# A change to a kernel

A Trainium2 kernel in raw Bass. Each change is traced through the code before it is run; then its result is given, and at the end why.

## The inputs

From the reference program:

~~~python
kernel_name = 'mk_seq_postln_d2_jaxref_r8_29ec37'
~~~

The reference program's inputs, by name, type and shape:

~~~text
L0_attn_resid_pre: float32 [8, 256, 128]
L0_attn_W_Q: float32 [16, 128, 64]
L0_attn_b_Q: float32 [16, 64]
L0_attn_W_K: float32 [16, 128, 64]
L0_attn_b_K: float32 [16, 64]
L0_attn_W_V: float32 [16, 128, 64]
L0_attn_b_V: float32 [16, 64]
L0_attn_W_O: float32 [16, 64, 128]
L0_attn_b_O: float32 [128]
L0_attn_ln1_w: float32 [128]
L0_attn_ln1_b: float32 [128]
L0_attn_ln2_w: float32 [128]
L0_attn_ln2_b: float32 [128]
L0_ffn_Wr: float32 [128, 16]
L0_ffn_br: float32 [16]
L0_ffn_W1: float32 [16, 128, 256]
L0_ffn_b1: float32 [16, 256]
L0_ffn_W2: float32 [16, 256, 128]
L0_ffn_b2: float32 [16, 128]
L1_attn_W1: float32 [1, 128]
L1_attn_b1: float32 [128]
L1_attn_W2: float32 [256, 128]
L1_ffn_wqkv: float32 [2, 128, 1536]
L1_ffn_q_scale: float32 [2, 64]
L1_ffn_k_scale: float32 [2, 64]
L1_ffn_wo: float32 [2, 512, 128]
L1_ffn_ln_g: float32 [2, 128]
L1_ffn_ln_b: float32 [2, 128]
L1_ffn_w1: float32 [2, 128, 682]
L1_ffn_b1: float32 [2, 682]
L1_ffn_w2: float32 [2, 341, 128]
L1_ffn_b2: float32 [2, 128]
~~~

## The kernel

This version passes the check below. Parts that the changes do not touch are left out, as marked.

~~~python
import concourse.bass as bass
from concourse import mybir
from contextlib import ExitStack
F32 = mybir.dt.float32
BF16 = mybir.dt.bfloat16
I32 = mybir.dt.int32
ALU = mybir.AluOpType
ACT = mybir.ActivationFunctionType
AX = mybir.AxisListType
P = 128
D = 128
B, S = 8, 256
TB = S // P
NT = B * TB
CH = 4
NC = NT // CH
EPS = 1e-5
H0, DH = 16, 64
PAIRS0 = H0 // 2
SLOTS = B * PAIRS0
# ... lines 21 to 26 stand in the diff
HID = 341
FCH = [(0, 128), (128, 128), (256, HID - 256)]
SCRATCH = 11264
NEG = -1e30
R_BQ, R_BK, R_BV, R_BO, R_LN1W, R_LN1B, R_CB1 = 0, 8, 16, 24, 25, 26, 27
R_B1, R_LV = 28, 60
LV = 8
FREE = 1
def build_program(nc, A, out):
    with ExitStack() as ctx:
        def sb(name, shape, dt=F32):
            return ctx.enter_context(nc.sbuf_tensor(name, shape, dt))
        def sem(name):
            return ctx.enter_context(nc.semaphore(name))
        psum = ctx.enter_context(nc.psum_tensor("psum", [P, 8, 512], F32))
        def bank(k):
            return psum[:, k, :]
        ident = sb("ident", [P, P])
        identb = sb("identb", [P, P], BF16)
        causal = sb("causal", [P, P])
        band0 = sb("band0", [P, 2, P], BF16)
        band1 = sb("band1", [P, 2, 192], BF16)
        shift = sb("shift", [P, P])
# ... lines 50 to 55 stand in the diff
        bo_all = sb("bo_all", [P, D])
        w_qkv0 = sb("w_qkv0", [P, PAIRS0, WCOLS])
        w_o0 = sb("w_o0", [P, PAIRS0, D])
        ln2w = sb("ln2w", [P, D])
        ln2b = sb("ln2b", [P, D])
        w_r = sb("w_r", [P, NE])
        br = sb("br", [P, NE])
        b2e = sb("b2e", [NE, D])
        w1c = sb("w1c", [P, D])
        w2c = sb("w2c", [P, 2, D])
        wqkv1 = sb("wqkv1", [P, 3 * INNER])
        wo1 = sb("wo1", [P, PAIRS1, D])
        wf1 = sb("wf1", [P, 2 * HID])
        wf2 = sb("wf2", [P, 3, D])
# ... lines 70 to 74 left out
        stream = sb("stream", [P, 3 * NT, D])
        x3 = stream[:, 0:NT, :]
        acc = stream[:, NT:2 * NT, :]
        x0 = stream[:, 2 * NT:3 * NT, :]
        x5 = x0
        big = sb("big", [P, SLOTS * S])
# ... lines 81 to 88 left out
        def carve(which, dims, dt=F32):
# ... lines 90 to 96 left out
        def from_big(*dims):
            return carve(0, dims)
        def from_scratch(*dims):
            return carve(1, dims)
        xT = sb("xT", [P, NT * P])
        comb = sb("comb", [P, NT, NE])
# ... lines 103 to 106 left out
        x_in = sem("x_in")
        w_in = sem("w_in")
        rows_zero = sem("rows_zero")
        rows_in = [sem(f"rows_in{i}") for i in range(2)]
        qkv_in, wo_in, bias_in = sem("qkv_in"), sem("wo_in"), sem("bias_in")
        const_ready = sem("const_ready")
        vec_ps = sem("vec_ps")
        vec_ready = sem("vec_ready")
        bo_ps = sem("bo_ps")
        phase_done = sem("phase_done")
# ... lines 117 to 123 left out
        a_var, a_rstd, a_xn, a_tr, a_xt = (sem(f"a_{n}") for n in ("var", "rstd", "xn", "tr", "xt"))
        xn = x3
        bv_wide = acc[:, 0:PAIRS0, :]
        bv_ready = sem("bv_ready")
        bo_ready = sem("bo_ready")
# ... lines 129 to 131 left out
        kZ = [from_scratch(2, S) for i in range(2)]
        vS = [from_scratch(TB, P) for i in range(2)]
        pr = [from_scratch(TB, 2, S) for i in range(2)]
        pt = [from_scratch(TB * S) for i in range(2)]
        mx = from_scratch(4)
# ... lines 137 to 142 stand in the diff
                                    "pt0", "pt1", "z", "zsb"))
        def score_bank(s, t):
            return bank(2 * s + t)
        def slot_live(g):
            return not isinstance(g, int) or 0 <= g < SLOTS
        def later(count):
            return not isinstance(count, int) or count > 0
        def run_slots(eng, slot):
            full = (2, SLOTS - 4)
            for g in range(-3, full[0]):
                slot(g, g % 2, g // 2)
            with eng.Fori(0, (full[1] - full[0]) // 2) as i:
                for s in range(2):
                    slot(i * 2 + (full[0] + s), s, i + full[0] // 2)
            for g in range(full[1], SLOTS):
                slot(g, g % 2, g // 2)
        at[1] = 0
        mid = [from_scratch(CH, D) for i in range(2)]
        uC = [from_scratch(CH, D) for i in range(2)]
        lg = from_scratch(NT, NE)
        ex = from_scratch(NT, NE)
        rmax = from_scratch(NT)
        rsum = from_scratch(NT)
        m8 = from_scratch(NT, 8)
        top2 = from_scratch(NT, 8)
# ... lines 168 to 183 stand in the diff
        x2 = [from_big(TB, D) for _ in range(4)]
        sqj = two(from_big, TB, D)
        ssq = two(from_big, TB)
        mq = two(from_big, TB)
        rn = two(from_big, TB)
        nrm = two(from_big, TB, D)
        xnT = [from_big(2 * S) for _ in range(4)]
        rel = two(from_big, TB * S)
        zb = two(from_big, S)
        az = two(from_big, S)
        sp = two(from_big, S)
        (e_var, e_rstd, e_x2, e_ssq, e_mq, e_rn, e_nrm, e_xnps, e_xn, e_sim, e_rel, e_ctr, e_zb, e_log, e_sp,
         e_o, e_y, e_yvar, e_yrstd, e_x3) = (sem(f"e_{n}") for n in (
# ... lines 197 to 204 left out
        v1 = two(from_big, TB, INNER)
        sq1 = two(from_big, INNER)
        t1 = two(from_big, INNER)
        t2 = two(from_big, INNER)
        qk = [two(from_big, 2 * INNER) for _ in range(2)]
        q1T = two(from_big, PAIRS1, S)
        k1Z = two(from_big, PAIRS1, 2, S)
# ... lines 212 to 231 left out
        (f_xc, f_xT, f_hT, f_qk, f_sq, f_rot, f_add, f_ss, f_rk, f_kn, f_rq, f_rq8, f_vps, f_v, f_tr, f_trs,
         f_s, f_nb, f_e, f_p, f_t, f_pt0, f_pt1, f_z, f_zsb, f_wo, f_xm, f_sh, f_var, f_rstd, f_hn,
         f_h2ps, f_h2, f_g, f_a, f_gl, f_hg, f_w2, f_x, f_zero, f_wqk, f_wv, f_wwo, f_wf1, f_wf2) = (
             sem(f"f_{n}") for n in (
# ... lines 236 to 238 left out
        layer_in = sem("layer_in")
        h_var, h_rstd, h_out = sem("h_var"), sem("h_rstd"), sem("h_out")
# ... lines 241 to 262 left out
        def run_steps(eng, step, after=None):
# ... lines 264 to 276 left out
        out_sem = sem("out_sem")
# ... lines 278 to 280 left out
        def _(sp_):
            sp_.dma_start(x0[:], A["L0_attn_resid_pre"].rearrange("b (t p) d -> p (b t) d", p=P)).then_inc(x_in, 16)
# ... lines 283 to 285 left out
            for r, name in ((R_BQ, "Q"), (R_BK, "K"), (R_BV, "V")):
                sp_.dma_start(vrows[0][r:r + PAIRS0, :], A[f"L0_attn_b_{name}"].rearrange("(a two) k -> a (two k)", two=2)
                              ).then_inc(rows_in[0], 16)
            for j, name in enumerate("QKV"):
                for h in range(2):
                    o = j * P + h * DH
                    sp_.dma_start(w_qkv0[:, :, o:o + DH],
                                  A[f"L0_attn_W_{name}"].rearrange("(a two) d k -> two d a k", two=2)[h]).then_inc(qkv_in, 16)
            sp_.dma_start(w_o0[:], A["L0_attn_W_O"].rearrange("h k d -> (h k) d").rearrange("(a p) d -> p a d", p=P)
                          ).then_inc(wo_in, 16)
            sp_.dma_start(bo_all[:], A["L0_attn_b_O"].partition_broadcast(P)).then_inc(bias_in, 16)
# ... lines 297 to 322 stand in the diff
            sp_.wait_ge(layer_in, 32)
            n_in = [32]
            def second(dst, src_):
                sp_.dma_start(dst, src_).then_inc(layer_in, 16)
                n_in[0] += 16
            for ready in (f_wqk, f_wv, f_wwo, f_wf1, f_wf2):
                sp_.sem_inc(ready, B)
# ... lines 330 to 333 left out
            sp_.sem_inc(f_wqk, B)
# ... lines 335 to 337 left out
            sp_.sem_inc(f_wv, B)
# ... lines 339 to 341 left out
            sp_.sem_inc(f_wwo, B)
            sp_.wait_ge(f_hg, B)
            second(lv[:], vec[:, R_LV + LV:R_LV + 2 * LV])
            layer1_load(second, 1, ("f1",))
            sp_.wait_ge(layer_in, n_in[0])
            sp_.sem_inc(f_wf1, B)
# ... lines 348 to 350 left out
            sp_.sem_inc(f_wf2, B)
# ... lines 352 to 357 left out
        def _(pool):
            pool.memset(mhalf[:], -0.5)
            pool.memset(onecol[:], 1.0)
            pool.memset(ident[:], 0.0)
# ... lines 362 to 367 left out
            pool.affine_select(out=ident[:], in_=ident[:], compare_op=ALU.not_equal, fill=1.0, base=0,
                               pattern=[[-1, P]], channel_multiplier=1)
            pool.affine_select(out=causal[:], in_=causal[:], compare_op=ALU.is_ge, fill=0.0, base=0,
                               pattern=[[-1, P]], channel_multiplier=1)
            pool.affine_select(out=band0[:], in_=band0[:], compare_op=ALU.is_ge, fill=NEG, base=0,
                               pattern=[[0, 2], [-1, P]], channel_multiplier=1)
            pool.affine_select(out=band1[:], in_=band1[:], compare_op=ALU.is_ge, fill=NEG, base=WIN,
                               pattern=[[0, 2], [-1, 192]], channel_multiplier=1)
            pool.affine_select(out=shift[:], in_=shift[:], compare_op=ALU.not_equal, fill=1.0, base=1,
                               pattern=[[-1, P]], channel_multiplier=1)
            pool.affine_select(out=carry[:], in_=carry[:], compare_op=ALU.not_equal, fill=1.0,
                               base=-(P - 1), pattern=[[-1, P]], channel_multiplier=1)
            pool.drain()
            pool.affine_select(out=band0[:], in_=band0[:], compare_op=ALU.is_ge, fill=NEG, base=WIN,
                               pattern=[[0, 2], [1, P]], channel_multiplier=-1)
# ... lines 383 to 388 stand in the diff
                pool.tensor_tensor(rstd[:, c, :], ve[:, c, :], mhalf[:, 0:CH], ALU.pow).then_inc(a_rstd, 1)
            end_phase(pool, 1)
            for s in range(2):
                pool.memset(kZ[s][64:P, 0, :], 0.0)
                pool.memset(kZ[s][0:64, 1, :], 0.0)
            pool.drain().then_inc(b_zero, 1)
            def rows(r, n, src, w=P):
                pool.dma_start(vrows[1][r:r + n, 0:w], src).then_inc(rows_in[1], 16)
            rows(R_B1, NE * KE, A["L0_ffn_b1"].rearrange("e (k p) -> (e k) p", p=P))
            for la in range(LAYERS):
                rows(R_LV + LV * la, 1, A["L1_ffn_ln_g"][la:la + 1, :])
                rows(R_LV + LV * la + 1, 1, A["L1_ffn_ln_b"][la:la + 1, :])
                for half in range(2):
                    for c, (o, w) in enumerate(FCH):
                        rows(R_LV + LV * la + 2 + 3 * half + c, 1,
                             A["L1_ffn_b1"][la:la + 1, half * HID + o:half * HID + o + w], w)
            def load(dst, src):
                pool.dma_start(dst, src).then_inc(w_in, 16)
            load(ln2w[:], A["L0_attn_ln2_w"].partition_broadcast(P))
            load(w_r[:], A["L0_ffn_Wr"])
            load(br[:], A["L0_ffn_br"].partition_broadcast(P))
            load(b2e[:], A["L0_ffn_b2"])
            load(w1c[:], A["L1_attn_W1"].rearrange("a d -> (a d)").partition_broadcast(P))
            load(w2c[:], A["L1_attn_W2"].rearrange("(a p) d -> p a d", p=P))
            load(tab[:], A["tables"].rearrange("j (t p) k -> p j t k", p=P))
            for j, name in enumerate(("q", "k")):
                load(qks[:, j], A[f"L1_ffn_{name}_scale"].rearrange("a b -> (a b)").partition_broadcast(P)
# ... lines 416 to 419 left out
            pool.tensor_tensor(x3, x0, bo_all[:].unsqueeze(1).to_broadcast([P, NT, D]), ALU.add)
            pool.drain()
            pool.tensor_tensor(x0, x0, ln2b[:].unsqueeze(1).to_broadcast([P, NT, D]), ALU.add)
            pool.drain().then_inc(c_x0, 1)
            end_phase(pool, 2)
            pool.memset(top2[:], -1.0)
# ... lines 426 to 429 left out
            for q in range(NC + 1):
                if q < NC:
                    pool.wait_ge(c_mid, q + 1)
                    pool.tensor_tensor(uC[q % 2], mid[q % 2], x0[:, q * CH:(q + 1) * CH, :], ALU.add).then_inc(c_u, 1)
                    pool.wait_ge(c_var, c_count(q, 0))
                    ln_rstd(q, 0)
# ... lines 436 to 445 stand in the diff
                pool.tensor_tensor(rstd[:, b % 2, 0:TB], ve[:, b % 2, 0:TB], mhalf[:, 0:TB], ALU.pow).then_inc(e_rstd, 1)
            def inverse_norm0(b):
                pool.wait_ge(e_mq, b + 1)
                pool.tensor_tensor(rn[b % 2][:], mq[b % 2][:], mhalf[:, 0:TB], ALU.pow).then_inc(e_rn, 1)
# ... lines 450 to 471 left out
            def copy_x(m):
# ... lines 473 to 476 left out
                pool.tensor_copy(xc[:], stream[:, bass.ds(m * TB, TB), :]).then_inc(f_xc, 1)
            def add_rot(m, s, i):
# ... lines 479 to 482 left out
                pool.tensor_tensor(qk[s][t][:, j * INNER:(j + 1) * INNER], t1[i % 2], t2[i % 2],
                                   ALU.add).then_inc(f_add, 1)
# ... lines 485 to 490 left out
            def scale_keys(m, s):
                pool.drain()
                for t in range(TB):
                    kk = qk[s][t][:, INNER:].rearrange("p (h k) -> p h k", h=H1)
                    last = pool.tensor_tensor(kk, kk, rqk[:, t, H1:].unsqueeze(2).to_broadcast([P, H1, DH]), ALU.mult)
                last.then_inc(f_kn, 1)
# ... lines 497 to 518 left out
        def _(act):
# ... lines 520 to 524 left out
            act.activation(bv_wide, vec[:, R_BV:R_BV + PAIRS0].unsqueeze(2).to_broadcast([P, PAIRS0, P]),
                           ACT.Copy).then_inc(bv_ready, 1)
# ... lines 527 to 531 left out
            act.wait_ge(b_zero, 2)
            def qk_out(g, s):
# ... lines 534 to 537 left out
                act.activation(kZ[s][0:64, 0, :], bank(6)[0:64, S:2 * S], ACT.Identity,
                               bias=wst[s][0:64, 3 * P + 1:3 * P + 2])
                act.activation(kZ[s][64:P, 1, :], bank(6)[64:P, S:2 * S], ACT.Identity,
                               bias=wst[s][64:P, 3 * P + 1:3 * P + 2]).then_inc(b_qksb, 1)
            def expo(g, s, t):
# ... lines 543 to 545 left out
                for h in range(2):
                    last = act.activation(pr[s][:, t, h, :], score_bank(s, t)[:, h * S:(h + 1) * S], ACT.Exp,
                                          bias=nb[s][:, 2 * t + h:2 * t + h + 1], scale=DH ** -0.5,
                                          accum_out=sm[s][:, 2 * t + h:2 * t + h + 1])
                last.then_inc(b_e, 1)
            def probs_out(g):
# ... lines 552 to 554 left out
                act.activation(pt[0][:], bank(4), ACT.Copy).then_inc(b_pt0, 1)
            def z_out(g):
                act.wait_ge(b_z, g + 1)
                apart(act)
                act.activation(zT[:, g, :], bank(4)[:, 0:S], ACT.Copy).then_inc(b_zsb, 1)
            def slot(g, s, h):
                if slot_live(g): probs_out(g)
                if slot_live(g + 1): expo(g + 1, 1 - s, 0)
                if slot_live(g + 1): expo(g + 1, 1 - s, 1)
                if slot_live(g): z_out(g)
                if slot_live(g + 3): qk_out(g + 3, 1 - s)
            run_slots(act, slot)
# ... lines 567 to 600 stand in the diff
                act.wait_ge(e_x2, b + 1)
                for t in range(TB):
                    last = act.activation(sqj[b % 2][:, t, :], x2[b % 4][:, t, :], ACT.Square,
                                          accum_out=ssq[b % 2][:, t:t + 1])
                last.then_inc(e_ssq, 1)
            def turned_out0(b):
# ... lines 607 to 609 left out
                act.activation(xnT[b % 4][:], bank(b % 2), ACT.Copy).then_inc(e_xn, 1)
# ... lines 611 to 613 left out
            def counter_out(b):
# ... lines 615 to 618 left out
                act.activation(z, bank(4 + b % 2)[:, 0:S], ACT.Identity, bias=vec[:, R_CB1:R_CB1 + 1])
# ... lines 620 to 624 left out
                act.activation(a, a, ACT.Ln, bias=onecol[:]).then_inc(e_log, 1)
# ... lines 626 to 633 left out
            def shift_in(m, s):
# ... lines 635 to 638 left out
                act.activation(hT[s][64:P, 1:S], bank(5)[64:P, 0:S - 1], ACT.Copy).then_inc(f_hT, 1)
# ... lines 640 to 644 left out
            def value_out(m, s, t):
# ... lines 646 to 648 left out
                act.activation(v1[s][:, t, :], bank(4 + t), ACT.Copy).then_inc(f_v, 1)
            def turned_out(m, s, u):
# ... lines 651 to 655 left out
                if u % 2:
                    act.activation(q1T[s][:, a:a + 2, :], src, ACT.Copy).then_inc(f_trs, 1)
                else:
                    act.activation(k1Z[s][0:64, a:a + 2, 0, :], src[0:64], ACT.Copy)
                    act.activation(k1Z[s][64:P, a:a + 2, 1, :], src[64:P], ACT.Copy).then_inc(f_trs, 1)
            def expo(m, s, a):
# ... lines 662 to 665 left out
                for t in range(TB):
                    for h in range(2):
# ... lines 668 to 671 left out
                        last = act.activation(o, src, ACT.Exp, bias=nb1[k][:, t, h:h + 1],
                                              scale=rq8[s][:, t, 2 * a + h:2 * a + h + 1],
                                              accum_out=sm1[k][:, t, h:h + 1])
                last.then_inc(f_e, 1)
            def probs_out(m, a):
                act.wait_ge(f_t, m * 4 + a + 1)
                act.activation(pt1[0][:], bank(2)[:, 0:3 * P], ACT.Copy).then_inc(f_pt0, 1)
            def z_out(m, s, a):
# ... lines 680 to 682 left out
                act.activation(oT1[s][:, a, :], bank(2)[:, 0:S], ACT.Copy).then_inc(f_zsb, 1)
            def normed_out(m):
                act.wait_ge(f_wf1, m + 1)
                act.wait_ge(f_h2ps, m + 1)
                act.activation(h2T[:], bank(6)[:, 0:S], ACT.Identity,
                               scale=lv[:, 0:1], bias=lv[:, 1:2]).then_inc(f_h2, 1)
            def gelus(m):
# ... lines 690 to 692 left out
                for c, (o, w) in enumerate(FCH):
                    last = act.activation(gl[0:w, c, :], hidden_bank(1, c), ACT.Gelu, bias=lv[0:w, 5 + c:6 + c])
                last.then_inc(f_gl, 1)
# ... lines 696 to 723 left out
        def _(pe):
            pe.wait_ge(const_ready, 1)
            pe.wait_ge(rows_in[0], 16 * N_ROWS[0])
            pe.transpose(bank(7)[:, 0:P], vrows[0][:], ident[:]).then_inc(vec_ps, 1)
# ... lines 728 to 739 left out
            pe.wait_ge(b_zero, 2)
            def project(g, s, turn):
                pe.wait_ge(staged[s], (turn + 1) * 32)
# ... lines 743 to 788 left out
            def attn_out0(c):
                if c >= 2:
                    pe.wait_ge(c_mid, c - 1)
                else:
                    pe.wait_ge((b_qksb, b_vsb)[c], SLOTS)
# ... lines 794 to 799 left out
                mm.then_inc(c_o, 1)
# ... lines 801 to 804 left out
            def turn_x1(c):
# ... lines 806 to 810 left out
                mm.then_inc(c_xtps, 1)
            pe.wait_ge(rows_in[1], 16 * N_ROWS[1])
            pe.transpose(bank(0)[:, 0:P], vrows[1][:], ident[:]).then_inc(vec_ps, 1)
# ... lines 814 to 816 left out
            def logits(c):
                pe.wait_ge(c_xt, c + 1)
                for t in range(c * CH, (c + 1) * CH):
                    mm = pe.matmul(bank(2)[:, t * NE:(t + 1) * NE], xT[:, t * P:(t + 1) * P], w_r[:],
# ... lines 821 to 827 left out
            def turn_comb(c):
                pe.wait_ge(c_comb, 1)
                if c:
                    pe.wait_ge(c_ct, c)
                for t in range(CH):
                    mm = pe.transpose(bank(6)[0:NE, t * P:(t + 1) * P], comb[:, c * CH + t, :], ident[:])
                mm.then_inc(c_ctps, 1)
            def bias_out(c):
                pe.wait_ge(c_ct, c + 1)
                if c:
                    pe.wait_ge(c_acc, c)
                for t in range(CH):
# ... lines 840 to 878 stand in the diff
                if b >= 2:
                    pe.wait_ge(e_xn, b - 1)
                for t in range(TB):
                    pe.transpose(bank(b % 2)[:, t * P:(t + 1) * P], x2[b % 4][:, t, :], ident[:])
                    mm = pe.transpose(bank(b % 2)[:, S + t * P:S + (t + 1) * P], nrm[b % 2][:, t, :], ident[:])
# ... lines 884 to 1074 left out
        def _(dve):
            def ln_stats(src, n, k, ready):
# ... lines 1077 to 1082 left out
                dve.tensor_scalar(ve[:, k, 0:n], mv[:, k, 0:n, 1], EPS, None, ALU.add).then_inc(ready, 1)
            def ln_apply(dst, src, n, k):
                for t in range(n):
                    last = dve.tensor_scalar(dst(t), src(t), mv[:, k, t, 0:1], rstd[:, k, t:t + 1],
                                             ALU.subtract, ALU.mult)
                return last
# ... lines 1089 to 1091 left out
            for c in range(NC + 1):
                if c < NC:
                    ln_stats(lambda t: x0[:, c * CH + t, :], CH, c, a_var)
                if c:
                    dve.wait_ge(a_rstd, c)
# ... lines 1097 to 1102 stand in the diff
            dve.wait_ge(bias_in, 32)
            dve.wait_ge(bo_ps, 1)
            dve.tensor_tensor(bo_all[:], bo_all[:], bank(5)[:, 0:D], ALU.add).then_inc(bo_ready, 1)
            mask = causal[:].unsqueeze(1).to_broadcast([P, 2, P])
            def neg_max(g, s):
                dve.wait_ge(b_s, g + 1)
                s0, s1 = (score_bank(s, t).rearrange("p (h n) -> p h n", h=2) for t in range(TB))
                dve.tensor_tensor(s0[:, :, 0:P], s0[:, :, 0:P], mask, ALU.mult)
                dve.tensor_tensor(s1[:, :, P:S], s1[:, :, P:S], mask, ALU.mult)
                dve.drain()
                dve.tensor_reduce(mx[:, 0:2], s0[:, :, 0:P], AX.X, ALU.max)
                dve.tensor_reduce(mx[:, 2:4], s1, AX.X, ALU.max)
                dve.drain()
                dve.tensor_scalar(nb[s][:, 0:2], mx[:, 0:2], -DH ** -0.5, 0.0, ALU.mult, ALU.min)
                dve.tensor_scalar(nb[s][:, 2:4], mx[:, 2:4], -DH ** -0.5, None, ALU.mult).then_inc(b_nb, 1)
            def normalise(g, s):
# ... lines 1119 to 1121 left out
                for t in range(TB):
                    for h in range(2):
                        last = dve.tensor_scalar(pr[s][:, t, h, :], pr[s][:, t, h, :], rs[:, 2 * t + h:2 * t + h + 1],
                                                 None, ALU.mult)
                last.then_inc(b_p, 1)
# ... lines 1127 to 1152 left out
            def mid_stats(c):
                dve.wait_ge(c_o, c + 1)
# ... lines 1155 to 1181 left out
            bc = lambda v: v.unsqueeze(2).to_broadcast([P, NT, NE])
            dve.wait_ge(c_top, 1)
            dve.wait_ge(c_lg, NC)
            dve.tensor_tensor(lg[:], bank(2)[:, 0:NT * NE].rearrange("p (t e) -> p t e", t=NT),
                              br[:].unsqueeze(1).to_broadcast([P, NT, NE]), ALU.add)
            dve.drain()
            dve.tensor_reduce(rmax[:], lg[:], AX.X, ALU.max)
            dve.drain()
            dve.tensor_tensor(lg[:], lg[:], bc(rmax[:]), ALU.subtract).then_inc(c_sub, 1)
            dve.wait_ge(c_exp, 1)
            dve.tensor_reduce(rsum[:], ex[:], AX.X, ALU.add)
            dve.drain()
            dve.reciprocal(rsum[:], rsum[:])
            dve.drain()
            dve.tensor_tensor(ex[:], ex[:], bc(rsum[:]), ALU.mult)
            dve.drain()
            for t in range(NT):
                dve.max(m8[:, t, :], ex[:, t, :])
            dve.drain()
            dve.tensor_copy(top2[:, :, 0:2], m8[:, :, 0:2])
            dve.tensor_tensor(rsum[:], m8[:, :, 0], m8[:, :, 1], ALU.add)
# ... lines 1203 to 1234 stand in the diff
            def normed(b):
                dve.wait_ge(e_rstd, b + 1)
                ln_apply(lambda t: x2[b % 4][:, t, :], lambda t: acc[:, b * TB + t, :], TB, b % 2).then_inc(e_x2, 1)
            def square_floor(b):
                dve.wait_ge(e_ssq, b + 1)
                dve.tensor_scalar(mq[b % 2][:], ssq[b % 2][:], 1e-12, None, ALU.max).then_inc(e_mq, 1)
            def unit_rows(b):
# ... lines 1242 to 1244 left out
                for t in range(TB):
                    last = dve.tensor_scalar(nrm[b % 2][:, t, :], x2[b % 4][:, t, :], rn[b % 2][:, t:t + 1], None, ALU.mult)
                last.then_inc(e_nrm, 1)
            def softplus(b):
# ... lines 1249 to 1251 left out
                dve.scalar_tensor_tensor(sp[b % 2][:], zb[b % 2][:], 0.0, az[b % 2][:], ALU.max, ALU.add).then_inc(e_sp, 1)
            def end_stats(b):
                y = x2[b % 4]
                dve.wait_ge(e_o, b + 1)
                dve.tensor_tensor(y[:], y[:], bank(6 + b % 2)[:, 0:S].rearrange("p (t d) -> p t d", t=TB), ALU.add)
# ... lines 1257 to 1272 left out
            dve.sem_inc(f_x, B)
            def rotate(m, i):
# ... lines 1275 to 1288 left out
                dve.tensor_tensor(o2[:, :, 32:64], src[:, :, 0:32], cb[:, :, 32:64], ALU.mult).then_inc(f_rot, 1)
# ... lines 1290 to 1293 left out
            def query_scales(m, s):
                dve.wait_ge(f_rq, m + 1)
                dve.tensor_scalar(rq8[s][:], rqk[:, :, 0:H1], 8.0, None, ALU.mult)
                dve.tensor_scalar(nrq8[s][:], rqk[:, :, 0:H1], -8.0, None, ALU.mult).then_inc(f_rq8, 1)
            def neg_max(m, s, a):
# ... lines 1299 to 1303 left out
                dve.tensor_tensor(nb1[k][:], mx1[k][:], nrq8[s][:, :, 2 * a:2 * a + 2], ALU.mult).then_inc(f_nb, 1)
            def normalise1(m, a):
# ... lines 1306 to 1309 left out
                for h in range(2):
                    dve.tensor_scalar(p0[k][:, h, :], p0[k][:, h, :], rs1[k][:, 0, h:h + 1], None, ALU.mult)
                    last = dve.tensor_scalar(p1[k][:, h, WIN:S], p1[k][:, h, WIN:S], rs1[k][:, 1, h:h + 1], None, ALU.mult)
                last.then_inc(f_p, 1)
# ... lines 1314 to 1316 left out
            def residual_mid(m, s):
                dve.wait_ge(f_wo, m + 1)
                dve.tensor_tensor(xm[s][:], stream[:, bass.ds(m * TB, TB), :],
                                  bank(6)[:, 0:S].rearrange("p (t d) -> p t d", t=TB), ALU.add).then_inc(f_xm, 1)
            def residual_out(m, s):
                dve.wait_ge(f_w2, m + 1)
                dve.tensor_tensor(stream[:, bass.ds(m * TB + NT, TB), :], xm[s][:],
                                  bank(7)[:, 0:S].rearrange("p (t d) -> p t d", t=TB), ALU.add).then_inc(f_x, 1)
# ... lines 1325 to 1331 left out
            def gate(m):
# ... lines 1333 to 1335 left out
                for c, (o, w) in enumerate(FCH):
                    last = dve.scalar_tensor_tensor(hg[0:w, c, :], hidden_bank(0, c), lv[0:w, 2 + c:3 + c],
                                                    gl[0:w, c, :], ALU.add, ALU.mult)
                last.then_inc(f_hg, 1)
# ... lines 1340 to 1380 left out
def rotary_tables():
# ... lines 1382 to 1386 left out
    base = ((half + np.float32(0.4 * DH)) / np.float32(1.4 * DH)).astype(np.float32)
# ... lines 1388 to 1394 left out
def kernel(**inputs):
# ... lines 1396 to 1399 left out
    arrays, A = {}, {}
    for name in _INS + ["tables"]:
        a = rotary_tables() if name == "tables" else np.ascontiguousarray(inputs[name])
        arrays[f"in_{name}"] = a
        A[name] = nc.dram_tensor(f"in_{name}", a.shape, mybir.dt.from_np(a.dtype), kind="ExternalInput").ap()
# ... lines 1405 to 1408 left out
~~~

## The check

Each version is built for the chip and then run in the instruction-level simulator with its race detector on. The run must end, and the outputs must be finite and agree with the reference within bounds. A version can fail by a data race, a semaphore race, a deadlock, NaN or inf, wrong values, a read of memory that it has not written, or a refusal by the build. The simulator fills memory that was never written with NaN and refuses most reads of bytes that still belong to an earlier tile.

## Change 1, to the kernel above

~~~diff
--- before.py
+++ after.py
@@ -21,6 +21,9 @@
 WCOLS = 3 * P + 2
 NE, HE = 16, 256
 KE = HE // P
+EROWS = NT * P
+TILES = 2 * NT + NE - 1
+WROW = HE + KE
 LAYERS, H1, WIN = 2, 8, 64
 INNER = H1 * DH
 PAIRS1 = H1 // 2
@@ -50,6 +53,11 @@
         carry = sb("carry", [P, P])
         mhalf = sb("mhalf", [P, TB * H1])
         onecol = sb("onecol", [P, 1])
+        lower = sb("lower", [P, P])
+        ones = sb("ones", [P, P])
+        ebase = sb("ebase", [P, NE])
+        within = sb("within", [P, NE, NT])
+        steps = sb("steps", [P, TILES])
         zrow = sb("zrow", [P, 1])
         vrows = [sb(f"vrows{i}", [P, P]) for i in range(2)]
         vec = sb("vec", [P, P])
@@ -137,6 +145,10 @@
         nb = [from_scratch(4) for i in range(2)]
         sm = [from_scratch(4) for i in range(2)]
         rs = from_scratch(4)
+        zfill = from_scratch(NE * EROWS * D // (SLOTS * P))
+        d_fill = sem("d_fill")
+        xd = nc.dram_tensor("routed_in", (NE * EROWS, D), F32, kind="Internal").ap()
+        xd_fill = xd.rearrange("(g p r) d -> p g (r d)", g=SLOTS, p=P)
         staged = [sem(f"b_staged{i}") for i in range(2)]
         (b_zero, b_qk, b_qksb, b_v, b_vsb, b_s, b_nb, b_e, b_p, b_t0, b_t1, b_pt0, b_pt1, b_z, b_zsb) = (
             sem(f"b_{n}") for n in ("zero", "qk", "qksb", "v", "vsb", "s", "nb", "e", "p", "t0", "t1",
@@ -168,16 +180,43 @@
         rest = from_scratch(NT, NE)
         combT = [from_scratch(CH * P)[0:NE] for i in range(2)]
         (c_x0, c_top, c_o, c_mid, c_u, c_var, c_rstd, c_x1, c_xtps, c_xt, c_lg, c_sub, c_exp, c_comb,
-         c_two, c_ctps, c_ct, c_yb, c_acc) = (sem(f"c_{n}") for n in (
+         c_ctps, c_ct, c_yb, c_acc) = (sem(f"c_{n}") for n in (
              "x0", "top", "o", "mid", "u", "var", "rstd", "x1", "xtps", "xt", "lg", "sub", "exp",
-             "comb", "two", "ctps", "ct", "yb", "acc"))
+             "comb", "ctps", "ct", "yb", "acc"))
         at[0] = 0
-        w1e = [sb(f"w1e{i}", [P, HE]) for i in range(2)]
-        w2e = [sb(f"w2e{i}", [P, KE, D]) for i in range(2)]
-        gE = [from_scratch(KE, CH * P) for i in range(2)]
-        b1x = [from_scratch(KE) for i in range(2)]
-        we_in = [sem(f"we_in{i}") for i in range(2)]
-        u_ready, g_ready, y_ready, acc_done = (sem(n) for n in ("u_ready", "g_ready", "y_ready", "acc_done"))
+        w1all = from_big(NE, WROW)
+        w2all = from_big(NE, KE, D)
+        got = [[from_big(D) for t in range(NT)] for k in range(2)]
+        sel = from_scratch(NT, NE)
+        hi = from_scratch(NT, NE)
+        incl = from_scratch(NE, NT)
+        pos = from_scratch(NT, NE)
+        slotf = from_scratch(2, NT)
+        wgt = from_scratch(2, NT)
+        ncnt = from_scratch(NE)
+        nlive = from_scratch(NE, NT)
+        nt_e = from_scratch(NE)
+        cum = from_scratch(NE)
+        past = from_scratch(TILES, NE)
+        tile_e = from_scratch(TILES)
+        tile_c = from_scratch(TILES)
+        tile_j = from_scratch(TILES)
+        sloti = sb("sloti", [P, 2, NT], I32)
+        tile_ei = sb("tile_ei", [1, TILES], I32)
+        tile_row = sb("tile_row", [1, TILES], I32)
+        xtile = [from_scratch(D) for i in range(4)]
+        xtT = [from_scratch(P) for i in range(2)]
+        w1s = [from_scratch(WROW) for i in range(2)]
+        gE = [from_scratch(KE, P) for i in range(2)]
+        otile = [from_scratch(D) for i in range(4)]
+        base = x0
+        od = nc.dram_tensor("routed_out", (NE * EROWS, D), F32, kind="Internal").ap()
+        x_tile = [sem(f"x_tile{i}") for i in range(4)]
+        o_tile = [sem(f"o_tile{i}") for i in range(4)]
+        (d_w, d_b1, d_sel, d_rank, d_pos, d_sent, d_map, d_tr, d_xT, d_up, d_g, d_down, d_out, d_base) = (
+            sem(f"d_{n}") for n in ("w", "b1", "sel", "rank", "pos", "sent", "map", "tr", "xT", "up", "g",
+                                    "down", "out", "base"))
+        got_in = [sem(f"got{c}") for c in range(NC)]
         at[0] = 0
         def two(make, *dims):
             return [make(*dims) for _ in range(2)]
@@ -297,26 +336,41 @@
             sp_.dma_start(ln2b[:], A["L0_attn_ln2_b"].partition_broadcast(P)).then_inc(bias_in, 16)
             sp_.wait_ge(phase_done, 4)
             sp_.wait_ge(qkv_in, 6 * 16)
+            sp_.wait_ge(b_zero, 1)
             def stage(b, a, g, s):
                 if later(g - 1):
                     sp_.wait_ge(b_v, g - 1)
                     sp_.wait_ge(b_qksb, g - 1)
                 sp_.dma_start(wst[s][:], w_qkv0[:, a, :]).then_inc(staged[s], 16)
                 sp_.dma_start(xst[s][:], xT[:, bass.ds(b * S, S)]).then_inc(staged[s], 16)
+                sp_.dma_start(xd_fill[:, bass.ds(g, 1), :].rearrange("p a n -> p (a n)"), zfill).then_inc(d_fill, 16)
             for a in range(PAIRS0):
                 stage(0, a, a, a % 2)
             with sp_.Fori(1, B) as b:
                 with sp_.Fori(0, PAIRS0 // 2) as pp:
                     for s in range(2):
                         stage(b, pp * 2 + s, b * PAIRS0 + pp * 2 + s, s)
-            for e in range(2):
-                sp_.dma_start(w1e[e][:], A["L0_ffn_W1"][e]).then_inc(we_in[e], 16)
-                sp_.dma_start(w2e[e][:], A["L0_ffn_W2"][e].rearrange("(k p) d -> p k d", p=P)).then_inc(we_in[e], 16)
-            with sp_.Fori(1, NE // 2) as i:
-                for e in range(2):
-                    sp_.wait_ge(y_ready, i * (2 * NC) + ((e - 1) * NC + 2))
-                    sp_.dma_start(w1e[e][:], A["L0_ffn_W1"][i * 2 + e]).then_inc(we_in[e], 16)
-                    sp_.dma_start(w2e[e][:], A["L0_ffn_W2"][i * 2 + e].rearrange("(k p) d -> p k d", p=P)).then_inc(we_in[e], 16)
+            sp_.wait_ge(c_o, NC)
+            sp_.dma_start(w1all[:, :, 0:HE], A["L0_ffn_W1"].rearrange("e d h -> d e h")).then_inc(d_w, 16)
+            for k in range(KE):
+                sp_.dma_start(w2all[:, :, k, :], A["L0_ffn_W2"].rearrange("e (k p) d -> k p e d", p=P)[k]
+                              ).then_inc(d_w, 16)
+            sp_.wait_ge(d_map, 1)
+            sp_.wait_ge(d_sent, 2 * NT * 16)
+            def fetch(j):
+                if j >= 4:
+                    sp_.wait_ge(d_tr, j - 3)
+                row = sp_.value_load(tile_row[0:1, j:j + 1], min_val=0, max_val=NE * EROWS - P)
+                sp_.dma_start(xtile[j % 4], xd[bass.ds(row, P), :]).then_inc(x_tile[j % 4], 16)
+            def put(j):
+                sp_.wait_ge(d_out, j + 1)
+                row = sp_.value_load(tile_row[0:1, j:j + 1], min_val=0, max_val=NE * EROWS - P)
+                sp_.dma_start(od[bass.ds(row, P), :], otile[j % 4]).then_inc(o_tile[j % 4], 16)
+            for j in range(TILES + 4):
+                if j < TILES:
+                    fetch(j)
+                if j >= 4:
+                    put(j - 4)
             sp_.wait_ge(phase_done, 16)
             sp_.dma_start(lv[:], vec[:, R_LV:R_LV + LV]).then_inc(layer_in, 16)
             sp_.dma_start(rotc[:], rot[:, 0]).then_inc(layer_in, 16)
@@ -383,6 +437,15 @@
             pool.affine_select(out=band1[:], in_=band1[:], compare_op=ALU.is_ge, fill=NEG, base=0,
                                pattern=[[0, 2], [1, 192]], channel_multiplier=-1)
             pool.tensor_copy(identb[:], ident[:])
+            pool.memset(lower[:], 1.0)
+            pool.memset(ones[:], 1.0)
+            pool.memset(within[:], 1.0)
+            pool.iota(ebase[:], [[EROWS, NE]], base=0, channel_multiplier=0, allow_small_or_imprecise_dtypes=True)
+            pool.iota(steps[:], [[1, TILES]], base=0, channel_multiplier=0, allow_small_or_imprecise_dtypes=True)
+            pool.drain()
+            pool.memset(within[:, :, 0], 0.0)
+            pool.affine_select(out=lower[:], in_=lower[:], compare_op=ALU.is_ge, fill=0.0, base=-1,
+                               pattern=[[1, P]], channel_multiplier=-1)
             pool.drain().then_inc(const_ready, 1)
             for c in range(NC):
                 pool.wait_ge(a_var, c + 1)
@@ -436,10 +499,19 @@
                 if q >= 1:
                     pool.wait_ge(c_var, c_count(q - 1, 1))
                     ln_rstd(q - 1, 1)
-            for c in range(NC):
-                y = acc[:, c * CH:(c + 1) * CH, :]
-                pool.wait_ge(c_xtps, c + 1)
-                pool.tensor_tensor(y, y, y, ALU.add).then_inc(c_two, 1)
+            pool.wait_ge(d_pos, 1)
+            pool.wait_ge(d_fill, SLOTS * 16)
+            for t in range(NT):
+                for k in range(2):
+                    pool.indirect_dma_start(out=xd, out_offset=bass.IndirectOffsetOnAxis(ap=sloti[:, k, t:t + 1], axis=0),
+                                            in_=acc[:, t, :], in_offset=None).then_inc(d_sent, 16)
+            for i in range(4):
+                pool.wait_ge(o_tile[i], 16 * len(range(i, TILES, 4)))
+            for t in range(NT):
+                for k in range(2):
+                    pool.indirect_dma_start(out=got[k][t], out_offset=None, in_=od,
+                                            in_offset=bass.IndirectOffsetOnAxis(ap=sloti[:, k, t:t + 1], axis=0)
+                                            ).then_inc(got_in[t // CH], 16)
             end_phase(pool, 3)
             def norm_rstd(b):
                 pool.wait_ge(e_var, b + 1)
@@ -567,34 +639,40 @@
             end_phase(act, 2)
             act.wait_ge(vec_ps, 2)
             act.activation(vec[:, R_B1:P], bank(0)[:, R_B1:P], ACT.Copy).then_inc(vec_ready, 1)
-            act.sem_inc(g_ready, 2)
+            act.drain()
+            act.wait_ge(c_o, NC)
+            act.activation(w1all[:, :, HE:WROW], vec[:, R_B1:R_B1 + NE * KE].rearrange("p (e k) -> p e k", k=KE),
+                           ACT.Copy).then_inc(d_b1, 1)
             for c in range(NC):
                 act.wait_ge(c_xtps, c + 1)
                 act.activation(xT[:, c * CH * P:(c + 1) * CH * P], bank(4 + c % 2), ACT.Copy).then_inc(c_xt, 1)
             act.wait_ge(c_sub, 1)
             act.activation(ex[:], lg[:], ACT.Exp).then_inc(c_exp, 1)
-            def gelu(n, u, e):
-                if u % NC == 0:
-                    act.activation(b1x[u // NC], vec[:, bass.ds(e * KE + R_B1, KE)], ACT.Copy)
-                    act.drain()
-                act.wait_ge(u_ready, n + 1)
-                act.wait_ge(y_ready, n + 1)
-                for kt in range(KE):
-                    last = act.activation(gE[u % 2][:, kt, :], bank(2 * (u % 2) + kt), ACT.Gelu,
-                                          bias=b1x[u // NC][:, kt:kt + 1])
-                last.then_inc(g_ready, 1)
             def comb_out(c):
                 act.wait_ge(c_ctps, c + 1)
                 if c >= 2:
                     act.wait_ge(c_yb, c - 1)
                 act.activation(combT[c % 2], bank(6)[0:NE, :], ACT.Copy).then_inc(c_ct, 1)
-            with act.Fori(0, NE // 2 - 1) as i:
-                for u in range(2 * NC):
-                    gelu(i * 2 * NC + u, u, i * 2 + u // NC)
-            for u in range(2 * NC):
-                gelu((NE // 2 - 1) * 2 * NC + u, u, NE - 2 + u // NC)
-                if u < NC:
-                    comb_out(u)
+            for c in range(NC):
+                comb_out(c)
+            def gelu(j):
+                act.wait_ge(d_up, j + 1)
+                if j >= 2:
+                    act.wait_ge(d_down, j - 1)
+                for kt in range(KE):
+                    last = act.activation(gE[j % 2][:, kt, :], bank(2 + j % 2)[:, kt * P:(kt + 1) * P], ACT.Gelu,
+                                          bias=w1s[j % 2][:, HE + kt:HE + kt + 1])
+                last.then_inc(d_g, 1)
+            def out_tile(j):
+                act.wait_ge(d_down, j + 1)
+                if j >= 4:
+                    act.wait_ge(o_tile[j % 4], 16 * (j // 4))
+                act.activation(otile[j % 4], bank(4 + j % 2)[:, 0:D], ACT.Copy).then_inc(d_out, 1)
+            for j in range(TILES + 1):
+                if j < TILES:
+                    gelu(j)
+                if j >= 1:
+                    out_tile(j - 1)
             end_phase(act, 3)
             act.preload_act_table_set("natural_log_exp_and_others")
             def squares(b):
@@ -840,39 +918,49 @@
                     mm = pe.matmul(bank(7)[:, t * P:(t + 1) * P], combT[c % 2][:, t * P:(t + 1) * P],
                                    b2e[:], start=True, stop=True)
                 mm.then_inc(c_yb, 1)
-            pe.sem_inc(y_ready, 2)
-            def up(n, u, turn):
-                if u % NC == 0:
-                    pe.wait_ge(we_in[u // NC % 2], (turn + 1) * 32)
-                pe.wait_ge(g_ready, n + 1)
+            pe.wait_ge(d_sel, 1)
+            flat = sel.rearrange("p t e -> p (t e)")
+            pe.matmul(bank(0)[:, 0:NT * NE], lower[:], flat, start=True, stop=True)
+            pe.matmul(bank(1)[:, 0:NT * NE].rearrange("p (e t) -> p e t", t=NT), ones[:],
+                      sel.rearrange("p t e -> p e t"), start=True, stop=True).then_inc(d_rank, 1)
+            for c in range(NC + 1):
+                if c < NC:
+                    turn_comb(c)
+                if c >= 1:
+                    bias_out(c - 1)
+            def turn_tile(j):
+                pe.wait_ge(x_tile[j % 4], 16 * (j // 4 + 1))
+                if j >= 2:
+                    pe.wait_ge(d_xT, j - 1)
+                pe.transpose(bank(j % 2)[:, 0:P], xtile[j % 4], ident[:]).then_inc(d_tr, 1)
+            def up(j):
+                pe.wait_ge(d_xT, j + 1)
+                if j >= 2:
+                    pe.wait_ge(d_g, j - 1)
                 for kt in range(KE):
-                    mm = pe.matmul(bank(2 * (u % 2) + kt), w1e[u // NC % 2][:, kt * P:(kt + 1) * P],
-                                   xT[:, (u % NC) * CH * P:(u % NC + 1) * CH * P], start=True, stop=True)
-                mm.then_inc(u_ready, 1)
-            def down(n, u):
-                pe.wait_ge(g_ready, n + 1 + 2)
-                pe.wait_ge(acc_done, n + 1)
-                for t in range(CH):
-                    for kt in range(KE):
-                        mm = pe.matmul(bank(4 + u % 2)[:, t * P:(t + 1) * P], gE[u % 2][:, kt, t * P:(t + 1) * P],
-                                       w2e[u // NC][:, kt, :], start=(kt == 0), stop=(kt == KE - 1))
-                mm.then_inc(y_ready, 1)
-            pe.wait_ge(vec_ready, 1)
-            up(0, 0, 0)
-            pe.wait_ge(c_comb, 1)
-            with pe.Fori(0, NE // 2 - 1) as i:
-                for u in range(2 * NC):
-                    up(i * 2 * NC + u + 1, u + 1, i + (u + 1) // (2 * NC))
-                    down(i * 2 * NC + u, u)
-            for u in range(2 * NC):
-                n = (NE // 2 - 1) * 2 * NC + u
-                if u + 1 < 2 * NC:
-                    up(n + 1, u + 1, NE // 2 - 1)
-                down(n, u)
-                if u < NC:
-                    turn_comb(u)
-                if 1 <= u <= NC:
-                    bias_out(u - 1)
+                    mm = pe.matmul(bank(2 + j % 2)[:, kt * P:(kt + 1) * P], w1s[j % 2][:, kt * P:(kt + 1) * P],
+                                   xtT[j % 2], start=True, stop=True)
+                mm.then_inc(d_up, 1)
+            def down(j):
+                e = pe.value_load(tile_ei[0:1, j:j + 1], min_val=0, max_val=NE - 1)
+                pe.wait_ge(d_g, j + 1)
+                if j >= 2:
+                    pe.wait_ge(d_out, j - 1)
+                for kt in range(KE):
+                    mm = pe.matmul(bank(4 + j % 2)[:, 0:D], gE[j % 2][:, kt, :], w2all[:, bass.ds(e, 1), kt, :],
+                                   start=(kt == 0), stop=(kt == KE - 1))
+                mm.then_inc(d_down, 1)
+            pe.wait_ge(d_map, 1)
+            pe.wait_ge(d_w, 3 * 16)
+            turn_tile(0)
+            turn_tile(1)
+            up(0)
+            for j in range(TILES):
+                if j + 2 < TILES:
+                    turn_tile(j + 2)
+                if j + 1 < TILES:
+                    up(j + 1)
+                down(j)
             end_phase(pe, 3)
             def turn0(b):
                 pe.wait_ge(e_nrm, b + 1)
@@ -1097,6 +1185,7 @@
                     ln_apply(lambda t: xn[:, (c - 1) * CH + t, :], lambda t: x0[:, (c - 1) * CH + t, :], CH,
                              c - 1).then_inc(a_xn, 1)
             end_phase(dve, 1)
+            dve.memset(zfill, 0.0)
             for s in range(2):
                 dve.memset(score_bank(s, 0).rearrange("p (h n) -> p h n", h=2)[:, :, P:S], 0.0)
             dve.drain().then_inc(b_zero, 1)
@@ -1203,32 +1292,100 @@
             dve.drain()
             dve.tensor_scalar(rsum[:], rsum[:], 1e-9, None, ALU.max)
             for t in range(NT):
-                dve.match_replace(rest[:, t, :], top2[:, t, :], ex[:, t, :], 0.0)
+                dve.match_replace(rest[:, t, :], top2[:, t, :], ex[:, t, :], -1.0)
             dve.drain()
             dve.reciprocal(rsum[:], rsum[:])
-            dve.tensor_tensor(rest[:], ex[:], rest[:], ALU.subtract)
-            dve.drain()
-            dve.tensor_tensor(comb[:], rest[:], bc(rsum[:]), ALU.mult).then_inc(c_comb, 1)
-            dve.sem_inc(acc_done, 2)
-            dve.wait_ge(c_two, NC)
-            def add_expert(n, u, e):
-                dve.wait_ge(y_ready, n + 1 + 2)
-                for t in range(CH):
-                    tt = (u % NC) * CH + t
-                    dve.scalar_tensor_tensor(acc[:, tt, :], bank(4 + u % 2)[:, t * P:(t + 1) * P],
-                                             comb[:, tt, e], acc[:, tt, :], ALU.mult, ALU.add)
-                dve.drain().then_inc(acc_done, 1)
-            with dve.Fori(0, NE // 2 - 1) as i:
-                for u in range(2 * NC):
-                    add_expert(i * 2 * NC + u, u, bass.ds(i * 2 + u // NC, 1))
-            for u in range(2 * NC):
-                e = NE - 2 + u // NC
-                add_expert((NE // 2 - 1) * 2 * NC + u, u, slice(e, e + 1))
-                if 1 <= u <= NC:
-                    y = acc[:, (u - 1) * CH:u * CH, :].rearrange("p t d -> p (t d)")
-                    dve.wait_ge(c_yb, u)
-                    dve.tensor_tensor(y, y, bank(7), ALU.add).then_inc(c_acc, 1)
-                    dve.drain()
+            dve.tensor_scalar(sel[:], rest[:], 0.0, None, ALU.is_lt)
+            dve.drain().then_inc(d_sel, 1)
+            dve.tensor_tensor(rest[:], ex[:], sel[:], ALU.mult)
+            dve.drain()
+            dve.tensor_tensor(comb[:], rest[:], bc(rsum[:]), ALU.mult)
+            dve.drain().then_inc(c_comb, 1)
+            dve.wait_ge(d_rank, 1)
+            total = bank(1)[:, 0:NT * NE].rearrange("p (e t) -> p e t", t=NT)
+            dve.tensor_tensor_scan(incl.rearrange("p e t -> p (e t)"), within[:].rearrange("p e t -> p (e t)"),
+                                   bank(1)[:, 0:NT * NE], 0.0, ALU.mult, ALU.add)
+            dve.drain()
+            dve.tensor_copy(ncnt, incl[:, :, NT - 1])
+            dve.tensor_tensor(pos, incl.rearrange("p e t -> p t e"), total.rearrange("p e t -> p t e"), ALU.subtract)
+            dve.drain()
+            dve.tensor_tensor(pos, pos, bank(0)[:, 0:NT * NE].rearrange("p (t e) -> p t e", e=NE), ALU.add)
+            dve.drain()
+            dve.tensor_tensor(pos, pos, ebase[:].unsqueeze(1).to_broadcast([P, NT, NE]), ALU.add)
+            dve.drain()
+            dve.tensor_tensor(pos, pos, sel, ALU.mult)
+            dve.drain()
+            dve.tensor_reduce(slotf[:, 0, :], pos, AX.X, ALU.max)
+            dve.tensor_reduce(slotf[:, 1, :], pos, AX.X, ALU.add)
+            dve.drain()
+            dve.tensor_tensor(slotf[:, 1, :], slotf[:, 1, :], slotf[:, 0, :], ALU.subtract)
+            dve.drain()
+            dve.tensor_copy(sloti[:], slotf)
+            dve.drain().then_inc(d_pos, 1)
+            n1 = ncnt[0:1, :]
+            dve.tensor_scalar(nlive[0:1], ebase[0:1, :].rearrange("p (a t) -> p a t", a=1).to_broadcast([1, NE, NT]),
+                              float(P) / EROWS, None, ALU.mult)
+            dve.drain()
+            dve.tensor_tensor(nlive[0:1], n1.unsqueeze(2).to_broadcast([1, NE, NT]), nlive[0:1], ALU.is_gt)
+            dve.drain()
+            dve.tensor_reduce(nt_e[0:1, :], nlive[0:1], AX.X, ALU.add)
+            dve.drain()
+            dve.tensor_tensor_scan(cum[0:1, :], ones[0:1, 0:NE], nt_e[0:1, :], 0.0, ALU.mult, ALU.add)
+            dve.drain()
+            dve.tensor_scalar(tile_j[0:1, :], cum[0:1, NE - 1:NE].to_broadcast([1, TILES]), -1.0, None, ALU.add)
+            dve.drain()
+            dve.tensor_tensor(tile_j[0:1, :], tile_j[0:1, :], steps[0:1, :], ALU.min)
+            dve.drain()
+            c1 = cum[0:1, :].unsqueeze(1).to_broadcast([1, TILES, NE])
+            dve.tensor_tensor(past[0:1], c1, tile_j[0:1, :].unsqueeze(2).to_broadcast([1, TILES, NE]), ALU.is_le)
+            dve.drain()
+            dve.tensor_reduce(tile_e[0:1, :], past[0:1], AX.X, ALU.add)
+            dve.drain()
+            dve.tensor_tensor(past[0:1], past[0:1], c1, ALU.mult)
+            dve.drain()
+            dve.tensor_reduce(tile_c[0:1, :], past[0:1], AX.X, ALU.max)
+            dve.drain()
+            dve.tensor_tensor(tile_c[0:1, :], tile_j[0:1, :], tile_c[0:1, :], ALU.subtract)
+            dve.drain()
+            dve.scalar_tensor_tensor(tile_c[0:1, :], tile_e[0:1, :], float(NT), tile_c[0:1, :], ALU.mult, ALU.add)
+            dve.drain()
+            dve.tensor_scalar(tile_c[0:1, :], tile_c[0:1, :], float(P), None, ALU.mult)
+            dve.tensor_copy(tile_ei[:], tile_e[0:1, :])
+            dve.drain()
+            dve.tensor_copy(tile_row[:], tile_c[0:1, :])
+            dve.drain().then_inc(d_map, 1)
+            dve.tensor_tensor(hi, pos, slotf[:, 0, :].unsqueeze(2).to_broadcast([P, NT, NE]), ALU.is_equal)
+            dve.drain()
+            dve.tensor_tensor(hi, hi, comb[:], ALU.mult)
+            dve.drain()
+            dve.tensor_reduce(wgt[:, 0, :], hi, AX.X, ALU.add)
+            dve.drain()
+            dve.tensor_tensor(hi, comb[:], hi, ALU.subtract)
+            dve.drain()
+            dve.tensor_reduce(wgt[:, 1, :], hi, AX.X, ALU.add)
+            for c in range(NC):
+                dve.wait_ge(c_yb, c + 1)
+                dve.scalar_tensor_tensor(base[:, c * CH:(c + 1) * CH, :].rearrange("p t d -> p (t d)"),
+                                         acc[:, c * CH:(c + 1) * CH, :].rearrange("p t d -> p (t d)"), 2.0, bank(7),
+                                         ALU.mult, ALU.add).then_inc(c_acc, 1)
+            dve.wait_ge(d_b1, 1)
+            dve.wait_ge(d_w, 3 * 16)
+            def take_tile(j):
+                e = dve.value_load(tile_ei[0:1, j:j + 1], min_val=0, max_val=NE - 1)
+                if j >= 2:
+                    dve.wait_ge(d_g, j - 1)
+                dve.tensor_copy(w1s[j % 2], w1all[:, bass.ds(e, 1), :].rearrange("p a n -> p (a n)"))
+                dve.wait_ge(d_tr, j + 1)
+                if j >= 2:
+                    dve.wait_ge(d_up, j - 1)
+                dve.tensor_copy(xtT[j % 2], bank(j % 2)[:, 0:P]).then_inc(d_xT, 1)
+            for j in range(TILES):
+                take_tile(j)
+            for t in range(NT):
+                dve.wait_ge(got_in[t // CH], CH * 2 * 16)
+                dve.scalar_tensor_tensor(acc[:, t, :], got[0][t], wgt[:, 0, t:t + 1], base[:, t, :], ALU.mult, ALU.add)
+                dve.drain()
+                dve.scalar_tensor_tensor(acc[:, t, :], got[1][t], wgt[:, 1, t:t + 1], acc[:, t, :], ALU.mult, ALU.add)
             end_phase(dve, 3)
             def norm_stats(b):
                 ln_stats(lambda t: acc[:, b * TB + t, :], TB, b % 2, e_var)
~~~

### Trace

1. Hunks in order.
 - Constants: EROWS = 2048, TILES = 47, WROW = 258.
 - SBUF tiles `lower`, `ones`, `ebase`, `within`, `steps`.
 - Scratch tile `zfill`, semaphore `d_fill`, DRAM `routed_in`.
 - Phase 3 buffers: `w1e`/`w2e` go. `w1all`, `w2all`, `got`, the routing tiles, `routed_out` and the d_* semaphores come.
 - Sync queue: a `b_zero` wait, a fill DMA per slot, weight loads, `fetch`/`put`.
 - Pool: constants, scatter, gather.
 - Scalar: bias copy into `w1all`, `gelu(j)`, `out_tile(j)`.
 - Tensor: rank matmuls, `turn_tile`, `up`, `down` over banks 0 to 5.
 - Vector: `zfill` memset, routing arithmetic, `take_tile`, final sums.

2. Space. `big` holds 64*256 = 16384 floats; `w1all` 4128 + `w2all` 4096 + `got` 4096 = 12320, which fits. Phase 3 scratch printed before the new names: mid 1024, uC 1024, lg 256, ex 256, rmax and rsum 32, m8 128, top2 128, rest 256, combT 1024, together 4128. New names come to about 4593, giving about 8721 against SCRATCH = 11264. Named tiles add 575 floats plus the small integer tiles and remove 1024 floats. Space closes, taking SCRATCH as a float count, since the body of `carve` is left out.

3. Fill shapes. `zfill` is 16*2048*128/(64*128) = 512 floats. `xd_fill` has g=64, p=128, r=4, so one row is 4*128 = 512. The 64 slots cover 32768 rows. `d_fill` ends at 64*16 = 1024, and Pool waits for exactly `SLOTS * 16`. That wait closes scatter against fill.

4. Who orders the write of `zfill` before the first fill DMA? The writer is `dve.memset(zfill, 0.0)` after `end_phase(dve, 1)`. It is followed by two score-bank memsets and `dve.drain().then_inc(b_zero, 1)`. The reader is the sync DMA in `stage`, behind `sp_.wait_ge(b_zero, 1)`. Pool also has `pool.drain().then_inc(b_zero, 1)` after its four kZ memsets. Thus `b_zero` goes to 2 by two increments from two engines. The readers on Scalar and Tensor both use `wait_ge(b_zero, 2)`; the new wait asks for 1.

5. Does something else order the Vector increment before the sync wait? `sp_.wait_ge(phase_done, 4)` is met by the phase 1 ends, and Vector's memset comes after its own phase 1 end. `qkv_in` counts loads only. The first trip of `stage`, g = 0, passes `later(-1)` as false and so waits for nothing. At g = 1 `later(0)` is false too. The fill DMAs of slots 0 and 1 are therefore protected by `b_zero >= 1` alone. If Pool arrives first, the value 1 comes from Pool and says nothing about `zfill`. Either increment can meet the wait. For g = 2 the wait on `b_v` chains through Tensor, which waited for 2, so later slots are safe. The fault stays with the first wait.

6. Does Pool's increment follow Vector's? Both run after their own phase 1 ends, and the printed Pool lines have no wait on Vector between `end_phase(pool, 1)` and the increment. The body of `end_phase` is left out; even a mutual barrier would leave the two increments unordered after it.

7. Routing numbers. `lower` keeps m - p - 1 >= 0, so the matmul gives the exclusive rank. The scan restarts at t = 0 of each expert because `within[:, :, 0]` is 0. `incl - total + rank + ebase` is then the slot. `match_replace` with -1.0 marks the top two and `is_lt` makes `sel`. Max, and sum minus max, give the two slots. The larger slot belongs to an expert above 0, so `hi` marks one entry. These values look right.

8. Tile ring. `fetch(4)` waits `d_tr >= 1`, and Tensor issues turn 0, turn 1, up 0. At j = 0 it does turn 2 (`d_xT >= 1`), up 1, down 0. A middle trip, j = 20, does turn 22 (`d_xT >= 21`), up 21 (`d_g >= 20`), down 20 (`d_out >= 19`). The last trip, j = 46, does down only. Scalar does gelu(j), then out_tile(j-1), which needs `d_down >= j`; gelu(j) needs `d_down >= j-1`. No cycle appears. Ring buffers and banks are reused behind `d_tr`, `d_xT`, `d_up`, `d_g`, `d_down`, `d_out` and `o_tile`.

9. Banks. Tensor waits for `d_map` before transposing into banks 0 and 1, and Vector's rank reads precede that. Banks 4 and 5 are rewritten by `down` after `d_g`, and Scalar's earlier `xT` copies precede those gelus in its queue. Bank 7 is reused behind `c_acc`.

10. Repeated tiles. `tile_j` is `min(steps, cum_last - 1)`. 4096 assignments give between 32 and 47 live tiles, so when fewer than 47 are live the last `put` calls write the same `od` rows. `put(46)` waits for `d_out`, and `out_tile(46)` waits only for the store of tile 42 through `o_tile[2]`. Nothing ahead of the store in `put(46)` waits for the store of tile 45. The Trainium skill's DMA page says two DMAs through one engine are not ordered, so this is a possible DRAM write race, though the bytes are equal. It comes much later and depends on the counts.

11. Weight region and `acc`. The loads into `big` wait `c_o >= NC`, as does the bias copy. Scatter reads of `acc` finish before fetches by `d_sent >= 512`. Vector rewrites `acc` only after `got_in`, downstream of that. Both close.

12. Ranking. The first fault met is `sp_.wait_ge(b_zero, 1)` on a semaphore that Pool and Vector each raise once without order between them. That ambiguity is in the code on every schedule, and the data race on `zfill` is its consequence on some. The duplicate stores come second. The forecast is a semaphore race, with a data race as the nearest alternative.

Verdict before the run: it fails with a semaphore race (chance of passing: 12 in 100).

### Result

The version failed with a semaphore race.

~~~text
SemaphoreRace: DVE (I-7469) increments semaphore 123:b_zero from 1 to 2 and is not ordered after SP (I-72)'s wait for it >= 1, which can be met by Pool (I-1682) (incremented it to 1) and also by this update: on hardware the wait may pass after either.
~~~

## Trying a fix

Step 5 found this fault: SP's wait for `b_zero` at 1 passes on Pool's increment, while DVE's increment from 1 to 2 alone vouches for `zfill`. A wait for 2 needs both. The other end of `zfill`, its reuse in phase 3, was not traced; the patch adds a wait for `d_fill` on Vector as a precaution.

~~~diff
--- before.py
+++ after.py
@@ -337,5 +337,5 @@
             sp_.wait_ge(phase_done, 4)
             sp_.wait_ge(qkv_in, 6 * 16)
-            sp_.wait_ge(b_zero, 1)
+            sp_.wait_ge(b_zero, 2)
             def stage(b, a, g, s):
                 if later(g - 1):
@@ -1296,4 +1296,5 @@
             dve.drain()
             dve.reciprocal(rsum[:], rsum[:])
+            dve.wait_ge(d_fill, SLOTS * 16)
             dve.tensor_scalar(sel[:], rest[:], 0.0, None, ALU.is_lt)
             dve.drain().then_inc(d_sel, 1)
~~~

Only two increments of `b_zero` exist, so 2 proves both and no later one races with the wait. The 64 fills raise `d_fill` to 1024 without needing anything from Vector's phase 3, so its new wait cannot close a cycle. The remaining risk is step 10: stores of a repeated last tile hit the same `routed_out` rows unordered. A detector that follows the loaded row numbers would report them, which weighs heavily. Chance of passing: 57 in 100.

The patched version failed with a data race.

~~~text
RaceCondition: Single-core race (core 0)
WRITE(routed_out) without proper synchronization with prior op WRITE(routed_out) that updates o_tile2 to 160, but this WRITE only waited on o_tile2 >= 144. Both are SDMA packets (numbered per (queue, engine) ring, over the whole run, in the order their producers registered them): prior is packets on HWDGE queue of SP (qSPDynamicHW) engines 0,1,2,3,4,5,6,7,8,9,10,11,12,13,14,15 (#289 on engine 0); current is packets on HWDGE queue of SP (qSPDynamicHW) engines 0,1,2,3,4,5,6,7,8,9,10,11,12,13,14,15 (#291 on engine 0): same ring (engine 0), but no packet from #289 up to (not including) #291 carrie [cut]
[cut]
~~~

### A second try, on top of the first

The first fault is gone, and another that it hid now shows: the two stores of step 10. The prior write raises `o_tile2` to 160 = 16 * 10, the tenth store of that ring slot, tile 38. The current write, two packets later on engine 0 with one fetch between, is then the store of tile 39; it knows only 144, the count that `out_tile(38)` asked for. The `min` with `cum` less one gives every step past the last live tile that tile's number, so `tile_row` repeats and `put` writes the same `routed_out` rows again. The message is cut inside its remark on the ring; a write after an earlier write is not ordered there. A repair can put each store's completion before the next store. A wait in `put` on the preceding tile's semaphore does so and chains over all repeats; slot reuse alone orders stores only four apart.

~~~diff
--- before.py
+++ after.py
@@ -365,4 +365,6 @@
             def put(j):
                 sp_.wait_ge(d_out, j + 1)
+                if j >= 1:
+                    sp_.wait_ge(o_tile[(j - 1) % 4], 16 * ((j - 1) // 4 + 1))
                 row = sp_.value_load(tile_row[0:1, j:j + 1], min_val=0, max_val=NE * EROWS - P)
                 sp_.dma_start(od[bass.ds(row, P), :], otile[j % 4]).then_inc(o_tile[j % 4], 16)
~~~

For tile 39 the new wait is `o_tile[2]` at 16 * 10 = 160, exactly the missing count. The awaited store was issued by the same queue one call earlier, so no cycle arises, and the next increment of that semaphore comes from a later `put`, after this wait. Repeated fetches only read `routed_in`, and Pool still waits for all final counts. What remains is an unseen fault in the gathers, final sums or numeric values. Chance of passing: 83 in 100.

The patched version passed the check.

The run confirms that both reported races are gone; the patched version was not run on a chip. The store wait cures the second race but adds more order than needed: stores of distinct live tiles now also wait for one another, and the sync queue's next fetch stands behind that wait, so their overlap is given up. Waiting only where `tile_row` repeats would suffice. Vector's `d_fill` wait rests on a guess at left-out scratch offsets and was not tested alone.

## Why change 1 failed

Two rules decide the case. For a wait for at least a count, an increment that it did not count is safe when ordered after the wait, or after the increments that were counted; `b_zero` had neither. Asking for 2 leaves no uncounted increment in the printed lines. The older readers on Scalar and Tensor already asked for 2, which protected them.

The second rule covers the stores: the Trainium skill's page on DMA says that one queue or engine does not order a write after an earlier write, and that the completion semaphore does. Change 1 introduced `put` and its repeated rows.

On a chip the ordering hole is real: the engines run independently, so the fills for g = 0 and 1 could read `zfill` before its memset ends. They fill rows 0 to 1023 of `routed_in`. Routed rows are overwritten by the scatter, so only padding rows keep stale bytes. Finite ones reach no gathered row. Non-finite ones might spread in `pe.transpose`, which the Trainium skill describes as a matmul with identity. Harm to the output is not settled; not run.

The trace in hindsight. Steps 4 and 5 decided the first failure, and step 10 foresaw the second. Recounted, and holding: 12320 floats in `big`, 4128 + 4593 = 8721 in scratch, 47 tiles, 512 for `d_sent`. Step 2 rested on the left-out body of `carve`, and steps 5 and 6 on that of `end_phase`; the first message settles that the increments were not ordered around the wait. The second places repeated stores at tiles 38 and 39, so at most 39 tiles were live. The trace looked at `zfill` where it is first written and read, and at the scatter behind `d_fill`, but not at the reuse of its scratch space in phase 3. The patched version adds a wait there, and no run shows whether it was needed.

To carry over. When a change adds a wait on an existing semaphore, list every engine that increments it; if two unordered engines each add 1 and neither increment is ordered after the wait, a wait for 1 proves neither one's work: let the wait ask for the full count, or give the awaited write a semaphore of its own. When clamped indices repeat, order the writes that share a destination by their completion semaphores, even on one queue and with equal bytes.
